# A change to a kernel

A Trainium2 kernel in raw Bass. Each change is traced through the code before it is run; then its result is given, and at the end why.

## The inputs

The reference program's inputs, by name, type and shape:

~~~text
x: float32 [8, 512, 256]
ctx_1024: float32 [8, 512, 256]
mask_SxS2_bk0: bool [512, 512]
L0_xattn_Wq: float32 [256, 256]
L0_xattn_Wk: float32 [256, 256]
L0_xattn_Wv: float32 [256, 256]
L0_xattn_Wo: float32 [256, 256]
L0_xattn_W_bias: float32 [512, 512]
L0_ffn_Ws: float32 [256, 8]
L0_ffn_bs: float32 [8]
L0_ffn_W1: float32 [8, 256, 1024]
L0_ffn_b1: float32 [8, 1024]
L0_ffn_W2: float32 [8, 1024, 256]
L0_ffn_b2: float32 [8, 256]
L1_xattn_Wq: float32 [256, 256]
L1_xattn_Wk: float32 [256, 256]
L1_xattn_Wv: float32 [256, 256]
L1_xattn_Wo: float32 [256, 256]
L1_ffn_Wq: float32 [256, 256]
L1_ffn_bq: float32 [256]
L1_ffn_Wk: float32 [256, 256]
L1_ffn_bk: float32 [256]
L1_ffn_Wv: float32 [256, 256]
L1_ffn_bv: float32 [256]
L1_ffn_Wo: float32 [256, 256]
L1_ffn_bo: float32 [256]
L1_ffn_ln1_g: float32 [256]
L1_ffn_ln1_b: float32 [256]
L1_ffn_ln2_g: float32 [256]
L1_ffn_ln2_b: float32 [256]
L1_ffn_gate_w: float32 [256, 8]
L1_ffn_gate_b: float32 [8]
L1_ffn_W1: float32 [8, 256, 1024]
L1_ffn_b1: float32 [8, 1024]
L1_ffn_W2: float32 [8, 1024, 256]
L1_ffn_b2: float32 [8, 256]
~~~

## The kernel

This version passes the check below. Parts that the changes do not touch are left out, as marked.

~~~python
from contextlib import ExitStack
import concourse.bass as bass
from concourse import mybir
F32 = mybir.dt.float32
BF16 = mybir.dt.bfloat16
U32 = mybir.dt.uint32
U8 = mybir.dt.uint8
ALU = mybir.AluOpType
ACT = mybir.ActivationFunctionType
AX = mybir.AxisListType
P = 128
B, S, D = 8, 512, 256
N = B * S
NC = N // P
CB = S // P
DC = D // P
E, F = 8, 1024
FC = F // P
H, HD = 16, 16
HG = 4
NG = H // HG
HC = H // DC
CAP = N // E
TOPK = 2
TILES_OF = {"L0": 512, "L1": 256}
TILE = TILES_OF["L1"]
TILES = {"L0": E * CAP // TILES_OF["L0"], "L1": (N * TOPK + E * (TILE - 1)) // TILE}
COLS = (TILES["L1"] + 2) * TILE // P
SLAB = 16
# ... lines 30 to 33 left out
STEPS = 3
Q_TERMS = (0, 0, 1, 1, 0, 2)
K_TERMS = (0, 1, 0, 1, 2, 0)
KR = 16 * len(Q_TERMS)
def past(n):
    return n + 1
class Stage:
    def __init__(self, nc, ctx, tag):
        self.nc, self.ctx, self.tag, self.sems = nc, ctx, tag, []
    def sb(self, name, shape, dt=F32):
        return self.ctx.enter_context(self.nc.sbuf_tensor(f"{self.tag}_{name}", shape, dt))
    def ps(self, name, shape, dt=F32):
        return self.ctx.enter_context(self.nc.psum_tensor(f"{self.tag}_{name}", shape, dt))
    def sem(self, name):
        self.sems.append(self.ctx.enter_context(self.nc.semaphore(f"{self.tag}_{name}")))
        return self.sems[-1]
    def pool_dma_sem(self, name):
        return self.ctx.enter_context(self.nc.semaphore(f"{self.tag}_{name}"))
    def set_semaphores(self, sp):
        for s in self.sems:
            sp.sem_inc(s, 1)
    def retire(self, sp, earlier):
        for s in earlier:
            sp.sem_clear(s)
def alone(eng):
    eng.nop(nofuse=True)
class Chain:
    def __init__(self, eng, sem, base=0):
        self.eng, self.sem, self.base, self.n = eng, sem, base, 0
    def __call__(self, ins):
        ins.then_inc(self.sem, 1)
        self.n += 1
        self.eng.wait_ge(self.sem, past(self.base + self.n))
        if not isinstance(self.base, int):
            alone(self.eng)
    def mark(self, ins):
        ins.then_inc(self.sem, 1)
        self.n += 1
    def await_last(self):
        self.eng.wait_ge(self.sem, past(self.base + self.n))
        alone(self.eng)
def aft_keys(nc, G, a):
    with ExitStack() as ctx:
        st = Stage(nc, ctx, "aft")
# ... lines 78 to 85 left out
        lane_i, token_i, spare_i = (st.sb(n, [P, w], mybir.dt.int32) for n, w in (("lane", P), ("tok", NC), ("spare", 1)))
# ... lines 87 to 100 left out
        with nc.Block() as block:
            @block.sync
            def _(sp):
                st.set_semaphores(sp)
                sp.dma_start(wk[:], a["L0_WkT"].rearrange("(c p) n -> p c n", p=P)).then_inc(ctx0_in, 16)
                for i in range(2):
                    here = slice(i * HALF * S, (i + 1) * HALF * S)
                    sp.dma_start(ctxT[:, :, here], a["ctxT"].rearrange("(c p) n -> p c n", p=P)[:, :, here]
                                 ).then_inc(ctx_in[i], 16)
                sp.dma_start(wv[:], a["L0_WvT"].rearrange("(c p) n -> p c n", p=P)).then_inc(wv_in, 16)
                sp.dma_start(raw[0][:], a["mask"].rearrange("(c p) k -> p c k", p=P)).then_inc(mask_in, 16)
                sp.dma_start(raw[1][:], a["maskT"].rearrange("(c p) k -> p c k", p=P)).then_inc(mask_in, 16)
                sp.dma_start(G["x"][:], a["x"].rearrange("b (c p) d -> p (b c) d", p=P)).then_inc(x_in, 16)
                sp.wait_ge(zeroed, past(1))
                for dst in (G["rows0"], G["rows1"], *G["sum0"]):
                    sp.dma_start(dst.rearrange("(c p) d -> p c d", p=P)[:, NC:, :],
                                 zero[:].unsqueeze(1).broadcast_to([P, 1, D])).then_inc(stored, 16)
                sp.wait_ge(x_in, past(16))
                sp.wait_ge(stored, past(48))
            @block.tensor
            def _(pe):
                for half in range(2):
                    pe.wait_ge(ctx_in[half], past(16 if half else 32))
                    with pe.Fori(half * HALF // 2, (half + 1) * HALF // 2) as pair:
                        for slot in range(2):
                            pe.wait_ge(keys_saved, past((pair * 2 + max(slot - 1, 0)) * DC))
                            alone(pe)
                            project(pe, wk, pair * 2 + slot, slot).then_inc(keys_ps, 1)
                pe.wait_ge(wv_in, past(16))
                pe.wait_ge(keys_saved, past(B * DC))
                with pe.Fori(0, B // 2) as pair:
                    for slot in range(2):
                        pe.wait_ge(summed, past((pair * 2 + max(slot - 1, 0)) * DC))
                        alone(pe)
                        project(pe, wv, pair * 2 + slot, slot).then_inc(vals_ps, 1)
            @block.scalar
            def _(act):
                with act.Fori(0, B // 2) as pair:
                    for slot in range(2):
                        b = pair * 2 + slot
                        act.wait_ge(keys_ps, past(b + 1))
                        for o in range(DC):
                            act.copy(keys[:, o, b, :], bank[slot][o][:]).then_inc(keys_saved, 1)
                with act.Fori(0, B) as b:
                    act.wait_ge(diff_ready, past(b + 1))
                    act.wait_ge(summed, past(b * DC))
                    for o in range(DC):
                        act.activation(ex[:, o, :], diff[:, o, :], ACT.Exp,
                                       accum_out=den[:, o:o + 1]).then_inc(ex_ready, 1)
# ... lines 150 to 170 left out
            def _(dve):
# ... lines 172 to 181 left out
                with dve.Fori(0, B // 2) as pair:
                    for slot in range(2):
# ... lines 184 to 187 left out
                        for o in range(DC):
                            dve.wait_ge(ex_ready, past(b * DC + o + 1))
                            dve.wait_ge(vals_ps, past(b + 1))
                            dve.tensor_tensor_reduce(ex[:, o, :], ex[:, o, :], bank[slot][o][:], 1.0, 0.0, ALU.mult,
                                                     ALU.add, num[:, o:o + 1]).then_inc(summed, 1)
                        dve.reciprocal(rden[:], den[:]).then_inc(dvec, 1)
                        dve.wait_ge(dvec, past(b * 2 + 1))
                        dve.wait_ge(summed, past(b * DC + DC))
                        dve.tensor_tensor(G["ratio"][:, :, b], num[:], rden[:], ALU.mult).then_inc(dvec, 1)
# ... lines 197 to 201 left out
                for i in range(2):
                    dve.tensor_scalar(G["bias"][i][:], raw[i][:], BIG, -BIG, ALU.mult, ALU.add).then_inc(vec, 1)
# ... lines 204 to 224 left out
def router_dve(dve, chain, logits, small, wide, exp_ready, ex_wait, psum_ready_inc, out):
# ... lines 226 to 228 left out
    dve.tensor_tensor(shifted[:], logits, top[:].unsqueeze(2).broadcast_to([P, CB, E]),
                      ALU.subtract).then_inc(psum_ready_inc, 1)
# ... lines 231 to 234 left out
def aft_tokens(nc, G, a):
    with ExitStack() as ctx:
        st = Stage(nc, ctx, "tok")
        G["tok_sems"] = st.sems
# ... lines 239 to 246 left out
        pt = [st.ps(f"pt{i}", [P, S]) for i in range(DC)]
# ... lines 248 to 254 left out
        s = {n: st.sem(n) for n in names}
        X, zero = G["x"], st.sb("zero", [P, D])
        def run(eng, step):
            step(-1, ("norm",))
            step(0, ("norm", "turn"))
            step(1, ("norm", "turn", "mix"))
            with eng.Fori(2, B - 1) as i:
                step(i, ("norm", "turn", "mix", "route"))
            step(B - 1, ("turn", "mix", "route"))
            step(B, ("mix", "route"))
            step(B + 1, ("route",))
        with nc.Block() as block:
            @block.sync
            def _(sp):
                st.set_semaphores(sp)
# ... lines 270 to 273 left out
                for dst in G["sum1"]:
                    sp.dma_start(dst.rearrange("(c p) d -> p c d", p=P),
                                 zero[:].unsqueeze(1).broadcast_to([P, NC + 1, D])).then_inc(s["sums_cleared"], 16)
                def step(i, parts):
# ... lines 278 to 282 left out
                    if "mix" in parts:
                        b = i - 1
                        here = bass.ds(b * CB, CB)
# ... lines 286 to 293 left out
            def _(pe):
                def step(i, parts):
                    if "mix" in parts:
# ... lines 297 to 299 left out
                        for o in range(DC):
                            for m in range(DC):
                                mm = pe.matmul(pq[o][:], wq[:, m, o * P:(o + 1) * P], xnT[:, m, :],
                                               start=m == 0, stop=m == DC - 1)
                        mm.then_inc(s["q_ps"], 1)
# ... lines 305 to 314 left out
                    if "mix" in parts:
# ... lines 316 to 318 left out
                        for t in range(CB):
                            for m in range(DC):
                                mm = pe.matmul(po[t // 2][:, t % 2 * D:(t % 2 + 1) * D], yT[:, m, t * P:(t + 1) * P],
                                               wo[:, m, :], start=m == 0, stop=m == DC - 1)
                        mm.then_inc(s["out_ps"], 1)
                    if "route" in parts:
# ... lines 325 to 327 left out
                        for t in range(CB):
                            pe.matmul(pl[:, t * E:(t + 1) * E], G["ones"][0:1, :], bs[:], start=True, stop=False)
                            for m in range(DC):
                                mm = pe.matmul(pl[:, t * E:(t + 1) * E], fxT[:, m, t * P:(t + 1) * P], ws[:, m, :],
                                               start=False, stop=m == DC - 1)
                        mm.then_inc(s["logits_ps"], 1)
# ... lines 334 to 362 left out
            def _(pool):
                def step(i, parts):
                    if "norm" in parts:
                        b = i + 1
                        pool.wait_ge(s["stats_ready"], past(b + 1))
                        norm_rstd(pool, G, Chain(pool, s["pchain"], b), mv[0], rstd[0]).then_inc(s["rstd_ready"], 1)
                    if "mix" in parts:
                        b = i - 1
                        pool.wait_ge(s["fstats_ready"], past(b + 1))
                        norm_rstd(pool, G, Chain(pool, s["fpchain"], b), mv[1], rstd[1]).then_inc(s["frstd_ready"], 1)
                pool.memset(zero[:], 0.0).then_inc(s["zeroed"], 1)
                run(pool, step)
# ... lines 375 to 427 left out
def expert_choice(nc, G):
    with ExitStack() as ctx:
        st = Stage(nc, ctx, "pick")
        low, gained = st.sb("low", [P, E], U32), st.sb("gained", [P, E], U32)
        cand, took = st.sb("cand", [P, STEPS, E], U32), st.sb("took", [P, STEPS, E])
        pair = st.sb("pair", [P, STEPS], U32)
# ... lines 434 to 437 left out
        keep, rank, scan = (st.sb(n, [P, E * NC]) for n in ("keep", "rank", "scan"))
        ptot, pin, pall = st.ps("ptot", [P, S]), st.ps("pin", [P, S]), st.ps("pall", [P, S])
        vchain, counted, totalled = (st.sem(n) for n in ("vchain", "counted", "totalled"))
# ... lines 441 to 444 left out
        with nc.Block() as block:
            @block.sync
            def _(sp):
                st.set_semaphores(sp)
                st.retire(sp, G["aft_sems"])
            @block.vector
            def _(dve):
# ... lines 452 to 459 left out
                with dve.Fori(0, ROUNDS) as i:
# ... lines 461 to 466 left out
                    dve.tensor_reduce(reach[:], cmp_[:], AX.X, ALU.add).then_inc(counted, 1)
# ... lines 468 to 481 left out
                dve.tensor_reduce(cnt[:], more[:], AX.X, ALU.add).then_inc(counted, 1)
# ... lines 483 to 491 left out
                in_front_dve(dve, chain, rank, scan, keep, pin, pall)
                chain(dve.scalar_tensor_tensor(out=rv, in0=rv, scalar=1.0, in1=more[:], op0=ALU.add, op1=ALU.mult))
                chain(dve.tensor_scalar(G["place"][:], rank[:], -1.0, None, ALU.add))
                chain(dve.tensor_copy(G["weight"][:].rearrange("p (e c) -> p e c", c=NC), prob))
            @block.tensor
            def _(pe):
                with pe.Fori(0, ROUNDS) as i:
                    pe.wait_ge(counted, past(i + 1))
                    pe.matmul(ptot[:, 0:STEPS * E], G["ones"][:], reach[:].rearrange("p k e -> p (k e)"),
                              start=True, stop=True).then_inc(totalled, 1)
                pe.wait_ge(counted, past(ROUNDS + 1))
                eq = equal[:].rearrange("p e c -> p (e c)")
                in_front_pe(pe, G, pin, pall, eq)
# ... lines 505 to 510 stand in the diff
        n_all, I32 = sets * per, mybir.dt.int32
        whole, high, low = (st.sb(n, [P, n_all], I32) for n in ("whole", "high", "low"))
        highf, lowf = st.sb("highf", [P, n_all]), st.sb("lowf", [P, n_all])
        dt = BF16 if cut else F32
        token_parts, weight_parts = (2, 3) if cut else (1, 1)
        parts = token_parts + weight_parts
        hot_low = [st.sb(f"hot_low{i}", [P, SLAB, P], dt) for i in range(2)]
        hot_high = st.sb("hot_high", [P, SLAB, cols], dt)
        scaled = [st.sb(f"scaled{i}", [P, SLAB, parts, cols], dt) for i in range(2)]
        sums, total = st.sb("sums", [P, sets, parts, cols]), st.sb("total", [P, 2, sets, cols])
        if cut:
            place_in = st.sb("place_in", [P, 1])
            chunk_at, within = st.sb("chunk_at", [P, NC], BF16), st.sb("within", [P, NC], BF16)
            rest, wparts = st.sb("rest", [P, n_all]), [st.sb(f"wpart{k}", [P, n_all], BF16) for k in range(3)]
        spare = st.sb("spare", [P, sets, cols])
        pt = st.ps("pt", [P, S])
        slabs = per // SLAB
        vchain, built, summed = (st.sem(n) for n in ("vchain", "built", "summed"))
        INIT, VPER = 7 + (8 if cut else 0), 2 * slabs
        lane = G["lane"]
        with nc.Block() as block:
            @block.sync
            def _(sp):
                st.set_semaphores(sp)
                if cut:
                    st.retire(sp, G["tok_sems"])
            @block.vector
            def _(dve):
                chain = Chain(dve, vchain)
                chain(dve.tensor_copy(whole[:], G["place"][:, 0:n_all]))
# ... lines 541 to 544 left out
                chain(dve.tensor_scalar(G["row"][:], G["spare1"][:].broadcast_to([P, COLS]), -1.0, None, ALU.add))
                chain(dve.memset(G["roww"][:], 0.0))
                if cut:
                    chain(dve.tensor_scalar(place_in[:], G["spare1"][:], -float(N), None, ALU.add))
                    chain(dve.tensor_scalar(chunk_at[:], G["token1"][:], place_in[:, 0:1], None, ALU.subtract))
                    chain(dve.tensor_copy(within[:], place_in[:].broadcast_to([P, NC])))
                    weight = G["weight"][:, 0:n_all]
# ... lines 552 to 560 left out
                with dve.Fori(0, sets) as r:
                    c = Chain(dve, vchain, r * VPER + INIT)
                    for s in range(slabs):
                        here, buf = bass.ds(r * per + s * SLAB, SLAB), s % 2
                        dve.wait_ge(summed, past(r * slabs + max(s - 1, 0)))
                        def chunks(t, width):
                            return t.unsqueeze(2).broadcast_to([P, SLAB, width])
# ... lines 568 to 571 left out
                        first = s * SLAB % NC
                        for n, (scale, by_token) in enumerate(scales):
                            rows_ = slice(first, first + SLAB) if by_token else here
                            dve.tensor_tensor(scaled[buf][:, :, n, :], hot_high[:], chunks(scale[:, rows_], cols),
                                              ALU.mult).then_inc(built, 1)
                        dve.wait_ge(built, past((r * slabs + s + 1) * parts))
                        alone(dve)
                    assert c.n == VPER
                dve.wait_ge(summed, past(sets * slabs))
# ... lines 581 to 586 left out
                chain(dve.tensor_scalar(spare[:], total[:, 0], 0.0, G["spare1"][:, 0:1], ALU.is_equal, ALU.mult))
                chain(dve.scalar_tensor_tensor(
                    out=G["row"][:, 0:sets * cols].rearrange("p (r c) -> p r c", c=cols), in0=total[:, 0],
                    scalar=-1.0, in1=spare[:], op0=ALU.add, op1=ALU.add))
                chain(dve.tensor_copy(G["roww"][:, 0:sets * cols].rearrange("p (r c) -> p r c", c=cols), total[:, 1]))
            @block.tensor
            def _(pe):
                with pe.Fori(0, sets) as r:
                    for s in range(slabs):
                        pe.wait_ge(built, past((r * slabs + s + 1) * parts))
                        alone(pe)
                        for i in range(SLAB):
                            mm = pe.matmul(pt[:, bass.ds(r * parts * cols, parts * cols)], hot_low[s % 2][:, i, :],
# ... lines 600 to 606 stand in the diff
        st = Stage(nc, ctx, "ex" + tag)
        w1, w2 = ([st.sb(f"{n}{i}", shape) for i in range(2)] for n, shape in (("w1", [P, DC, F]), ("w2", [P, FC, D])))
        b1, b2 = ([st.sb(f"{n}{i}", shape) for i in range(2)] for n, shape in (("b1", [P, FC]), ("b2", [P, D])))
# ... lines 610 to 615 stand in the diff
        ph = [st.ps(f"ph{i}", [P, size]) for i in range(2)]
        po = [st.ps(f"po{i}", [P, D]) for i in range(2)]
        names = ("w1_in0", "w1_in1", "w2_in0", "w2_in1", "get_ready", "turned", "xgT_ready", "hid_ps", "hid_ready", "out_ps", "ys_ready",
                 "put_ready", "biased")
        (w1_in0, w1_in1, w2_in0, w2_in1, get_ready, turned, xgT_ready, hid_ps, hid_ready, out_ps, ys_ready, put_ready, biased) = (st.sem(n) for n in names)
        gathered = [st.pool_dma_sem(f"gathered{i}") for i in range(2)]
        added = [st.pool_dma_sem(f"added{i}") for i in range(len(sums))]
        ADDS = TC // len(sums)
        w1_in, w2_in = (w1_in0, w1_in1), (w2_in0, w2_in1)
        def run(eng, tile, begin=0):
            with eng.Fori(begin // 2, tiles // 2) as pair:
                tile(pair * 2, 0, pair)
# ... lines 628 to 633 stand in the diff
            def _(sp):
                st.set_semaphores(sp)
                def load(t, slot, pair):
                    e = t if tag == "L0" else sp.value_load(G["owner"][0:1, bass.ds(t, 1)], min_val=0, max_val=E - 1)
                    if not (isinstance(t, int) and t < 2):
                        sp.wait_ge(hid_ready, past((t - 1) * FC))
                        alone(sp)
                    sp.dma_start(w1[slot][:], W1[bass.ds(e, 1)].rearrange("e (c p) f -> p (e c) f", p=P)
                                 ).then_inc(w1_in[slot], 16)
                    sp.dma_start(b1[slot][:], b1d[bass.ds(e, 1)].rearrange("e p c -> p (e c)")).then_inc(w1_in[slot], 16)
                    if not (isinstance(t, int) and t < 2):
                        sp.wait_ge(ys_ready, past((t - 1) * TC))
                        alone(sp)
                    sp.dma_start(w2[slot][:], W2[bass.ds(e, 1)].rearrange("e (c p) d -> p (e c) d", p=P)
                                 ).then_inc(w2_in[slot], 16)
                    sp.dma_start(b2[slot][:], b2d[bass.ds(e, 1), :].broadcast_to([P, D])).then_inc(w2_in[slot], 16)
                load(0, 0, 0)
                sp.wait_ge(turned, past(1))
                load(1, 1, 0)
                if shift:
                    sp.dma_start(shift[:], a["L1_ln2_b"].broadcast_to([P, D])).then_inc(shift_in, 16)
                run(sp, load, 2)
# ... lines 656 to 661 stand in the diff
                    for c in range(TC):
                        pool.indirect_dma_start(
                            out=xg[slot][:, c, :], out_offset=None, in_=rows,
                            in_offset=bass.IndirectOffsetOnAxis(ap=get[slot][:, c:c + 1], axis=0)
                        ).then_inc(gathered[slot], 16)
                def tile(t, slot, pair):
# ... lines 668 to 673 stand in the diff
                            pool.wait_ge(sem, (t - 1) * ADDS * 16)
                            alone(pool)
                    pool.tensor_copy(put[slot][:], G["row"][:, bass.ds(t * TC, TC)]).then_inc(put_ready, 1)
                    pool.wait_ge(put_ready, past(t + 1))
                    for c in range(TC):
                        pool.wait_ge(ys_ready, past(t * TC + c + 1))
                        into, turn_ = c % len(sums), c // len(sums)
                        if not (isinstance(t, int) and t * ADDS + turn_ == 0):
                            alone(pool)
                            pool.wait_ge(added[into], (t * ADDS + turn_) * 16)
                        alone(pool)
                        pool.indirect_dma_start(
                            out=sums[into], out_offset=bass.IndirectOffsetOnAxis(ap=put[slot][:, c:c + 1], axis=0),
                            in_=ys[slot][:, c, :], in_offset=None, compute_op=ALU.add).then_inc(added[into], 16)
                fetch(0, 0)
                fetch(1, 1)
                tile(0, 0, 0)
                tile(1, 1, 0)
                run(pool, tile, 2)
                for sem in added:
                    pool.wait_ge(sem, tiles * ADDS * 16)
                for slot in range(2):
                    pool.wait_ge(gathered[slot], (tiles + 2 + 1 - slot) // 2 * TC * 16)
            @block.tensor
            def _(pe):
                def turn_rows(slot, pair):
                    pe.wait_ge(gathered[slot], (pair + 1) * TC * 16)
                    for m in range(DC):
                        for c in range(TC):
# ... lines 703 to 709 stand in the diff
                        pe.wait_ge(hid_ready, past(t * FC + max(f - 1, 0)))
                        for m in range(DC):
# ... lines 712 to 717 stand in the diff
                    for c in range(TC):
                        pe.wait_ge(ys_ready, past(t * TC + max(c - 1, 0)))
                        for f in range(FC):
# ... lines 721 to 727 stand in the diff
                    act.wait_ge(out_ps, past(t * TC))
                    for f in range(FC):
                        act.wait_ge(hid_ps, past(t * FC + f + 1))
                        act.activation(hid[:, f, :], ph[f % 2][:], gelu, bias=b1[slot][:, f:f + 1]).then_inc(hid_ready, 1)
                run(act, tile)
            @block.vector
            def _(dve):
                def save_turned():
                    for m in range(DC):
                        ins = dve.tensor_copy(xgT[:, m, :], pt[m][:])
                    ins.then_inc(xgT_ready, 1)
                def add_shift(here):
                    n = here.stop - here.start
                    dve.tensor_tensor(G["x"][:, here, :], G["x"][:, here, :],
                                      shift[:].unsqueeze(1).broadcast_to([P, n, D]), ALU.add)
                dve.wait_ge(turned, past(1))
                save_turned()
# ... lines 745 to 751 stand in the diff
                    dve.wait_ge(put_ready, past(t + 1))
                    for c in range(TC):
                        out = ys[slot][:, c, :]
                        dve.wait_ge(out_ps, past(t * TC + c + 1))
                        dve.tensor_tensor(out, po[c % 2][:], b2[slot][:], ALU.add).then_inc(biased, 1)
                        dve.wait_ge(biased, past(t * TC + c + 1))
# ... lines 758 to 764 stand in the diff
QUADS = ROUND // HG
PROBS = 2 * HG
LAG = HG + 2
VW = HD + 1
TOPS = 3
PIECES = {"k": 2, "q": 2, "v": 2, "y": 2, "l": 2}
def job_pieces(name):
    return PIECES.get(name[0], 1) if name[:3] != "neg" else 1
def job_table(self_, first, last):
# ... lines 774 to 783 left out
class Jobs:
    BEFORE = {"a": ["turn0+", "turn1+", "k0+", "q0+", "k1+", "q1+", "v0+", "v1+"], "d": ["neg0+"]}
    BEHIND = {"d": ["out3-", "y0-", "y1-"], "a": ["att0-", "att1-"]}
    def __init__(self, self_):
        names = {k: {bank: [n for _, b, n in job_table(self_, *k) if b == bank] for bank in "ad"}
                 for k in ((True, False), (False, False), (False, True))}
        self.names, self.self_ = names, self_
# ... lines 791 to 799 left out
def attention(nc, G, a, tag, self_):
    with ExitStack() as ctx:
        st = Stage(nc, ctx, "at" + tag)
# ... lines 803 to 810 left out
        tops, rest = [st.sb(f"tops{i}", [P, CB, HG]) for i in range(2)], st.sb("rest", [P, CB, HG])
# ... lines 812 to 817 left out
        ps = [st.ps(f"ps{i}", [P, S]) for i in range(2)]
# ... lines 819 to 840 left out
        s = {n: st.sem(n) for n in names}
        X, J = G["x"], Jobs(self_)
# ... lines 843 to 853 left out
        def run(eng, before, batch, behind):
            before()
            batch(0, 0)
            with eng.Fori(0, (B - 2) // 2) as pair:
                batch(pair * 2 + 1, 1)
                batch(pair * 2 + 2, 0)
            batch(B - 1, 1)
            behind()
# ... lines 862 to 869 left out
        with nc.Block() as block:
            @block.sync
            def _(sp):
                st.set_semaphores(sp)
# ... lines 874 to 880 left out
                if self_:
# ... lines 882 to 886 left out
                    for dst, name, width in ((bo, "bo", D), (gb, "gate_b", E), (gain, "ln1_g", D), (shift, "ln1_b", D)):
                        sp.dma_start(dst[:], a[f"{tag}_{name}"].broadcast_to([P, width])).then_inc(s["loaded"], 16)
# ... lines 889 to 893 left out
                def fill(b, par, o):
                    for i, (n, terms) in enumerate((("k", K_TERMS), ("q", Q_TERMS))):
                        sp.wait_ge(s[f"cut{o}"], past(b * 2 + i + 1))
                        for k, part in enumerate(terms):
                            sp.dma_start(stack[n][par][16 * k:16 * k + 16, o * HC:(o + 1) * HC, :],
                                         parts[n][part][:, o, :]).then_inc(s[f"stacked{o}"], 16)
# ... lines 900 to 913 left out
                def batch(b, par):
                    first, last = first_last(b)
# ... lines 916 to 936 left out
            def _(pe):
# ... lines 938 to 941 left out
                def project(w, x_, o, pieces):
                    for m in pieces:
                        mm = pe.matmul(pj["a"][:], w[:, m, o * P:(o + 1) * P], x_[:, m, :],
                                       start=m == 0, stop=m == DC - 1)
                    return mm
                def by_token(bank, xT_, w, half, pieces):
                    for i in pieces:
                        t, out = half * 2 + i, pj[bank][:, i * D:(i + 1) * D]
                        for m in range(DC):
                            mm = pe.matmul(out, xT_[:, m, t * P:(t + 1) * P], w[:, m, :],
# ... lines 952 to 1001 left out
                def score_step(b, par, g, n):
# ... lines 1003 to 1010 left out
                    mm = pe.matmul(ps[i % 2][:], stack["k"][par][0:KR + 3, h, kc * P:(kc + 1) * P],
                                   stack["q"][par][0:KR + 3, h, :], start=True, stop=self_)
                    if not self_:
                        mm = pe.matmul(ps[i % 2][:], G["identb"][:], G["bias"][1][:, kc, :], start=False, stop=True)
                    mm.then_inc(s["s_ps"], 1)
                def value_quad(b, par, g, kc):
# ... lines 1017 to 1023 left out
                    for j in range(HG):
                        h = g * HG + j
                        mm = pe.matmul(po[j * 32:j * 32 + 32, :], vals[par][:, kc, h * VW:h * VW + 32],
                                       prob[(i + j) % PROBS][:], start=kc == 0, stop=kc == CB - 1)
                    mm.then_inc(s["pv_done"], 1)
                def before():
                    pe.wait_ge(s["loaded"], past(16 * LOADS))
                    if self_:
                        pe.wait_ge(s["spread"], past(1))
                        for m in range(DC):
                            mm = pe.matmul(po[:, 0:D], prob[0][:, m * P:(m + 1) * P], wo[:, m, :],
                                           start=m == 0, stop=m == DC - 1)
                        mm.then_inc(s["fold_ps"], 1)
# ... lines 1037 to 1043 left out
                def batch(b, par):
                    first, last = first_last(b)
# ... lines 1046 to 1084 left out
            def _(act):
# ... lines 1086 to 1119 left out
                def batch(b, par):
                    first, last = first_last(b)
# ... lines 1122 to 1234 left out
            def _(dve):
# ... lines 1236 to 1347 left out
                def before():
                    if self_:
                        dve.wait_ge(s["loaded"], past(16 * LOADS))
                        dve.tensor_copy(prob[0][:, 0:DC * P].rearrange("p (m q) -> p m q", q=P),
                                        bv[:].unsqueeze(2).broadcast_to([P, DC, P])).then_inc(s["spread"], 1)
# ... lines 1353 to 1369 left out
                def batch(b, par):
                    first, last = first_last(b)
# ... lines 1372 to 1423 left out
def top_experts(nc, G):
    with ExitStack() as ctx:
        st = Stage(nc, ctx, "top")
        tiles = TILES["L1"]
        ahead, tie = st.sb("ahead", [P, NC, E, E]), st.sb("tie", [P, NC, E, E])
        rank, chosen, at, got = (st.sb(n, [P, E, NC]) for n in ("rank", "chosen", "at", "got"))
        front, scan, keep = (st.sb(n, [P, E * NC]) for n in ("front", "scan", "keep"))
        full = st.sb("full", [P, E, N // TILE])
        steps, size, first, last = (st.sb(n, [P, w]) for n, w in
# ... lines 1433 to 1436 left out
        vchain, flagged, counted = (st.sem(n) for n in ("vchain", "flagged", "counted"))
# ... lines 1438 to 1441 left out
        with nc.Block() as block:
            @block.sync
            def _(sp):
                st.set_semaphores(sp)
            @block.tensor
            def _(pe):
                pe.wait_ge(flagged, past(1))
                in_front_pe(pe, G, pin, pall, chosen[:].rearrange("p e c -> p (e c)")).then_inc(counted, 1)
            @block.vector
            def _(dve):
# ... lines 1452 to 1459 left out
                dve.tensor_scalar(chosen[:], rank[:], float(TOPK), None, ALU.is_lt).then_inc(flagged, 1)
                chain(dve.tensor_scalar(steps[:], G["lane"][:, 0:N // TILE], float(TILE), None, ALU.mult))
# ... lines 1462 to 1471 left out
                                        to(G["lane"][0:1, 0:tiles], [1, tiles, E], 2), ALU.is_le))
# ... lines 1473 to 1483 left out
def finish(nc, G, a, out):
    with ExitStack() as ctx:
        st = Stage(nc, ctx, "fin")
        stats = [st.sb(f"stats{i}", [P, CB, 6]) for i in range(2)]
        mv, rstd, nbias = st.sb("mv", [P, NC, 2]), st.sb("rstd", [P, NC]), st.sb("nbias", [P, NC])
        gain, Y, X = st.sb("gain", [P, D]), st.sb("y", [P, NC, D]), G["x"]
        names = ("gain_in", "chunked", "stats_ready", "pchain", "rstd_ready", "normed", "gained_v", "gained_p",
                 "ready", "stored")
        gain_in, chunked, stats_ready, pchain, rstd_ready, normed, gained_v, gained_p, ready, stored = (
            st.sem(n) for n in names)
        y_in = [st.sem(f"y_in{b}") for b in range(B)]
# ... lines 1495 to 1499 left out
        with nc.Block() as block:
            @block.sync
            def _(sp):
                st.set_semaphores(sp)
                for b in range(B):
                    sp.dma_start(batch(Y, b), batch(G["sum1"][0][0:N, :].rearrange("(c p) d -> p c d", p=P), b)
                                 ).then_inc(y_in[b], 16)
                    if b == 0:
                        sp.dma_start(gain[:], a["L1_ln2_g"].broadcast_to([P, D])).then_inc(gain_in, 16)
                for b in range(B):
                    sp.wait_ge(ready, past(b + 1))
                    sp.dma_start(batch(out.rearrange("b (c p) d -> p (b c) d", p=P), b), batch(X, b)
                                 ).then_inc(stored, 16)
                sp.wait_ge(stored, past(16 * B))
            @block.gpsimd
            def _(pool):
                chain = Chain(pool, pchain)
                def rstds(b):
                    here = slice(b * CB, (b + 1) * CB)
                    pool.wait_ge(stats_ready, past(b + 1))
                    chain(pool.tensor_scalar(rstd[:, here], mv[:, here, 1], EPS, None, ALU.add))
                    chain(pool.tensor_tensor(rstd[:, here], rstd[:, here], G["mhalf"][:, 0:CB], ALU.pow))
                    chain(pool.tensor_tensor(nbias[:, here], mv[:, here, 0], rstd[:, here], ALU.mult))
                    pool.tensor_scalar(nbias[:, here], nbias[:, here], -1.0, None, ALU.mult).then_inc(rstd_ready, 1)
                pool.wait_ge(gain_in, past(16))
                for b in range(B):
                    rstds(b)
                    if b % 2:
                        pool.wait_ge(normed, past(b))
                        gain_mult(pool, b - 1).then_inc(gained_p, 1)
            @block.scalar
            def _(act):
                for b in range(B):
                    act.wait_ge(y_in[b], past(16))
                    act.wait_ge(rstd_ready, past(b + 1))
                    for c in range(b * CB, (b + 1) * CB):
                        ins = act.activation(Y[:, c, :], Y[:, c, :], ACT.Identity, bias=nbias[:, c:c + 1],
                                             scale=rstd[:, c:c + 1])
                    ins.then_inc(normed, 1)
            @block.vector
            def _(dve):
# ... lines 1541 to 1549 left out
                def write(b):
# ... lines 1551 to 1557 left out
                    dve.tensor_tensor(batch(X, b), batch(X, b), batch(Y, b), ALU.add).then_inc(ready, 1)
# ... lines 1559 to 1564 left out
def build(nc, a, out):
    with ExitStack() as ctx:
        def sb(name, shape, dt=F32):
            return ctx.enter_context(nc.sbuf_tensor(name, shape, dt))
        def dram(name, shape):
            return nc.dram_tensor(name, shape, F32, kind="Internal").ap()
        G = {
# ... lines 1572 to 1574 left out
            "lane": sb("lane", [P, P]), "token1": sb("token1", [P, NC]), "spare1": sb("spare1", [P, 1]),
            "bias": [sb(f"bias{i}", [P, CB, S], BF16) for i in range(2)],
            "ratio": sb("ratio", [P, DC, B]), "prob": sb("prob", [P, NC, E]),
            "place": sb("place", [P, E * NC]), "weight": sb("weight", [P, E * NC]),
            "row": sb("row", [P, COLS], U32), "roww": sb("roww", [P, COLS]),
            "owner": sb("owner", [1, TILES["L1"]], mybir.dt.int32),
            "rows0": dram("rows0", [N + P, D]), "rows1": dram("rows1", [N + P, D]),
            "sum0": [dram("sum0", [N + P, D])], "sum1": [dram("sum1", [N + P, D])],
        }
# ... lines 1584 to 1591 stand in the diff
        lists(nc, G, "L1", 1, TOPK * NC, COLS, False)
        experts(nc, G, a, "L1", ACT.Gelu)
        finish(nc, G, a, out)
def kernel(**inputs):
    import numpy as np
    import concourse.bacc as bacc
    from concourse.bass_utils import run_bass_kernel_spmd
    i = {k: np.asarray(v) for k, v in inputs.items()}
# ... lines 1600 to 1632 left out
~~~

## The check

Each version is built for the chip and then run in the instruction-level simulator with its race detector on. The run must end, and the outputs must be finite and agree with the reference within bounds. A version can fail by a data race, a semaphore race, a deadlock, NaN or inf, wrong values, a read of memory that it has not written, or a refusal by the build. The simulator fills memory that was never written with NaN and refuses most reads of bytes that still belong to an earlier tile. The race detector takes semaphore waits and drains, with what follows from them, as order. Queue order serves between TensorE's matmuls and transposes, except in the row-tile case below; on another engine it does not order a compute instruction's write after an earlier compute instruction's read, whatever the distance. It also counts as data races, when nothing orders them, two engines on one PSUM bank and 32-partition quadrant, reads included; two matmuls from different row tiles of one tiling mode into one bank and quadrant; and two Pool instructions in which different Q7 cores both read or both write the same 16 partitions, the cores being counted from each operand's start partition. A wait on an engine's compute instruction covers its earlier compute instructions. Most reads of SBUF or PSUM bytes last written under another tensor's name are refused, padding included.

## Change 1, to the kernel above

~~~diff
--- before.py
+++ after.py
@@ -505,6 +505,99 @@
                 pe.matmul(ptot[:, 0:E], G["ones"][:], cnt[:], start=True, stop=True).then_inc(totalled, 1)
                 pe.wait_ge(counted, past(ROUNDS + 2))
                 in_front_pe(pe, G, pin, pall, more[:].rearrange("p e c -> p (e c)")).then_inc(totalled, 1)
+FIRST = 2
+class EarlyLists:
+    COLS, PARTS, SLABS = CAP // P, 5, NC // SLAB
+    def __init__(self, nc, ctx):
+        st = Stage(nc, ctx, "early")
+        n_all, cols = E * NC, self.COLS
+        self.highf, self.lowf = st.sb("highf", [P, n_all]), st.sb("lowf", [P, n_all])
+        self.hot_low = [st.sb(f"hot_low{i}", [P, SLAB, P], BF16) for i in range(2)]
+        self.hot_high = st.sb("hot_high", [P, SLAB, cols], BF16)
+        self.scaled = [st.sb(f"scaled{i}", [P, SLAB, self.PARTS, cols], BF16) for i in range(2)]
+        self.chunk_at, self.within = st.sb("chunk_at", [P, NC], BF16), st.sb("within", [P, NC], BF16)
+        self.wparts = [st.sb(f"wpart{k}", [P, n_all], BF16) for k in range(3)]
+        self.sums, self.total = st.sb("sums", [P, self.PARTS, cols]), st.sb("total", [P, 2, cols])
+        self.spare = st.sb("spare", [P, cols])
+        self.tables = [(self.chunk_at, True), (self.within, True)] + [(w, False) for w in self.wparts]
+    def slab(self, dve, G, chain, built, r, s):
+        cols, here = self.COLS, bass.ds(r * NC + s * SLAB, SLAB)
+        def chunks(t, width):
+            return t.unsqueeze(2).broadcast_to([P, SLAB, width])
+        chain(dve.tensor_tensor(self.hot_low[s][:], G["lane"][:].unsqueeze(1).broadcast_to([P, SLAB, P]),
+                                chunks(self.lowf[:, here], P), ALU.is_equal))
+        chain(dve.tensor_tensor(self.hot_high[:], G["lane"][:, 0:cols].unsqueeze(1).broadcast_to([P, SLAB, cols]),
+                                chunks(self.highf[:, here], cols), ALU.is_equal))
+        first = s * SLAB % NC
+        for n, (scale, by_token) in enumerate(self.tables):
+            rows_ = slice(first, first + SLAB) if by_token else here
+            dve.tensor_tensor(self.scaled[s][:, :, n, :], self.hot_high[:], chunks(scale[:, rows_], cols),
+                              ALU.mult).then_inc(built, 1)
+    def sum_slab(self, pe, pt, s):
+        for i in range(SLAB):
+            mm = pe.matmul(pt[:, 0:self.PARTS * self.COLS], self.hot_low[s][:, i, :],
+                           self.scaled[s][:, i, :, :].rearrange("p k c -> p (k c)"),
+                           start=s == 0 and i == 0, stop=s == self.SLABS - 1 and i == SLAB - 1)
+        return mm
+    ENTRY = 5
+    def enter(self, dve, G, chain, pt, r):
+        cols, here = self.COLS, bass.ds(r * self.COLS, self.COLS)
+        chain(dve.tensor_copy(self.sums[:].rearrange("p k c -> p (k c)"), pt[:, 0:self.PARTS * cols]))
+        chain(dve.tensor_reduce(self.total[:, 0], self.sums[:, 0:2, :].rearrange("p k c -> p c k"), AX.X, ALU.add))
+        chain(dve.tensor_reduce(self.total[:, 1], self.sums[:, 2:, :].rearrange("p k c -> p c k"), AX.X, ALU.add))
+        chain(dve.tensor_scalar(self.spare[:], self.total[:, 0], 0.0, G["spare1"][:, 0:1], ALU.is_equal, ALU.mult))
+        chain(dve.scalar_tensor_tensor(out=G["row"][:, here], in0=self.total[:, 0], scalar=-1.0, in1=self.spare[:],
+                                       op0=ALU.add, op1=ALU.add))
+        return dve.tensor_copy(G["roww"][:, here], self.total[:, 1])
+def first_lists(nc, G, early):
+    with ExitStack() as ctx:
+        st = Stage(nc, ctx, "liL0")
+        n_all, I32 = E * NC, mybir.dt.int32
+        whole, high, low = (st.sb(n, [P, n_all], I32) for n in ("whole", "high", "low"))
+        place_in, rest = st.sb("place_in", [P, 1]), st.sb("rest", [P, n_all])
+        pt = [st.ps(f"pt{i}", [P, S]) for i in range(FIRST)]
+        vchain, built, summed, entered = (st.sem(n) for n in ("vchain", "built", "summed", "entered"))
+        SLABS, PARTS = early.SLABS, early.PARTS
+        with nc.Block() as block:
+            @block.sync
+            def _(sp):
+                st.set_semaphores(sp)
+                st.retire(sp, G["tok_sems"])
+            @block.vector
+            def _(dve):
+                chain = Chain(dve, vchain)
+                chain(dve.tensor_copy(whole[:], G["place"][:, 0:n_all]))
+                chain(dve.tensor_scalar(high[:], whole[:], 7, None, ALU.logical_shift_right))
+                chain(dve.tensor_scalar(low[:], whole[:], P - 1, None, ALU.bitwise_and))
+                chain(dve.tensor_copy(early.highf[:], high[:]))
+                chain(dve.tensor_copy(early.lowf[:], low[:]))
+                chain(dve.tensor_scalar(G["row"][:], G["spare1"][:].broadcast_to([P, COLS]), -1.0, None, ALU.add))
+                chain(dve.memset(G["roww"][:], 0.0))
+                chain(dve.tensor_scalar(place_in[:], G["spare1"][:], -float(N), None, ALU.add))
+                chain(dve.tensor_scalar(early.chunk_at[:], G["token1"][:], place_in[:, 0:1], None, ALU.subtract))
+                chain(dve.tensor_copy(early.within[:], place_in[:].broadcast_to([P, NC])))
+                weight, wparts = G["weight"][:, 0:n_all], early.wparts
+                chain(dve.tensor_copy(wparts[0][:], weight))
+                chain(dve.tensor_tensor(rest[:], weight, wparts[0][:], ALU.subtract))
+                chain(dve.tensor_copy(wparts[1][:], rest[:]))
+                chain(dve.tensor_tensor(rest[:], rest[:], wparts[1][:], ALU.subtract))
+                chain(dve.tensor_copy(wparts[2][:], rest[:]))
+                for r in range(FIRST):
+                    for s in range(SLABS):
+                        if r:
+                            dve.wait_ge(summed, past(r * SLABS))
+                        early.slab(dve, G, chain, built, r, s)
+                        dve.wait_ge(built, past((r * SLABS + s + 1) * PARTS))
+                for r in range(FIRST):
+                    dve.wait_ge(summed, past((r + 1) * SLABS))
+                    early.enter(dve, G, chain, pt[r], r).then_inc(entered, 1)
+                    dve.wait_ge(entered, past(r + 1))
+            @block.tensor
+            def _(pe):
+                for r in range(FIRST):
+                    for s in range(SLABS):
+                        pe.wait_ge(built, past((r * SLABS + s + 1) * PARTS))
+                        early.sum_slab(pe, pt[r], s).then_inc(summed, 1)
 def lists(nc, G, tag, sets, per, cols, cut):
     with ExitStack() as ctx:
         st = Stage(nc, ctx, "li" + tag)
@@ -600,7 +693,7 @@
                                            scaled[s % 2][:, i, :, :].rearrange("p k c -> p (k c)"),
                                            start=s == 0 and i == 0, stop=s == slabs - 1 and i == SLAB - 1)
                         mm.then_inc(summed, 1)
-def experts(nc, G, a, tag, gelu):
+def experts(nc, G, a, tag, gelu, early=None):
     rows, sums, tiles, size = G["rows" + tag[1]], G["sum" + tag[1]], TILES[tag], TILES_OF[tag]
     TC = size // P
     with ExitStack() as ctx:
@@ -610,6 +703,10 @@
         put, get = [st.sb(f"put{i}", [P, TC], U32) for i in range(2)], [st.sb(f"get{i}", [P, TC], U32) for i in range(2)]
         xg, xgT = [st.sb(f"xg{i}", [P, TC, D]) for i in range(2)], st.sb("xgT", [P, DC, size])
         hid, ys = st.sb("hid", [P, FC, size]), [st.sb(f"ys{i}", [P, TC, D]) for i in range(2)]
+        if early:
+            plist = st.ps("plist", [P, S])
+            built, summed, entered, lchain = (st.sem(n) for n in ("built", "summed", "entered", "lchain"))
+            LPER = early.SLABS * 2 + early.ENTRY
         shift = st.sb("shift", [P, D]) if tag == "L1" else None
         shift_in = st.sem("shift_in") if tag == "L1" else None
         pt = [st.ps(f"pt{i}", [P, size]) for i in range(DC)]
@@ -628,6 +725,11 @@
                 tile(pair * 2 + 1, 1, pair)
             if tiles % 2:
                 tile(tiles - 1, 0, tiles // 2)
+        def run_lists(eng, tile):
+            for begin, end, with_list in ((0, (tiles - FIRST) // 2, True), ((tiles - FIRST) // 2, tiles // 2, False)):
+                with eng.Fori(begin, end) as pair:
+                    tile(pair * 2, 0, pair, with_list)
+                    tile(pair * 2 + 1, 1, pair, with_list)
         W1, W2, b1d, b2d = (a[f"{tag}_{n}"] for n in ("W1", "W2", "b1", "b2"))
         with nc.Block() as block:
             @block.sync
@@ -656,6 +758,9 @@
             @block.gpsimd
             def _(pool):
                 def fetch(t, slot):
+                    if early and not isinstance(t, int):
+                        pool.wait_ge(entered, past(t - FIRST + 1))
+                        alone(pool)
                     pool.tensor_copy(get[slot][:], G["row"][:, bass.ds(t * TC, TC)]).then_inc(get_ready, 1)
                     pool.wait_ge(get_ready, past(t + 1))
                     alone(pool)
@@ -668,6 +773,8 @@
                     pool.wait_ge(gathered[slot], (pair + 1) * TC * 16)
                     pool.wait_ge(turned, past(t + 1))
                     alone(pool)
+                    if early and isinstance(t, int):
+                        pool.wait_ge(entered, past(t + 1))
                     fetch(t + 2, slot)
                     if not (isinstance(t, int) and t < 2):
                         for sem in added:
@@ -703,7 +810,7 @@
                             ins = pe.transpose(pt[m][:, c * P:(c + 1) * P], xg[slot][:, c, m * P:(m + 1) * P], G["ident"][:])
                     ins.then_inc(turned, 1)
                 turn_rows(0, 0)
-                def tile(t, slot, pair):
+                def tile(t, slot, pair, with_list=False):
                     pe.wait_ge(w1_in[slot], past((pair + 1) * 32))
                     pe.wait_ge(xgT_ready, past(t + 1))
                     for f in range(FC):
@@ -712,6 +819,12 @@
                             mm = pe.matmul(ph[f % 2][:], w1[slot][:, m, f * P:(f + 1) * P], xgT[:, m, :],
                                            start=m == 0, stop=m == DC - 1)
                         mm.then_inc(hid_ps, 1)
+                        if with_list and f % (FC // early.SLABS) == FC // early.SLABS - 1:
+                            part = f // (FC // early.SLABS)
+                            pe.wait_ge(built, past((t * early.SLABS + part + 1) * early.PARTS))
+                            if part == 0:
+                                pe.wait_ge(entered, past(t))
+                            early.sum_slab(pe, plist, part).then_inc(summed, 1)
                     turn_rows(1 - slot, pair + slot)
                     pe.wait_ge(hid_ready, past(t * FC + FC))
                     pe.wait_ge(w2_in[slot], past((pair + 1) * 32))
@@ -721,7 +834,10 @@
                             mm = pe.matmul(po[c % 2][:], hid[:, f, c * P:(c + 1) * P], w2[slot][:, f, :],
                                            start=f == 0, stop=f == FC - 1)
                         mm.then_inc(out_ps, 1)
-                run(pe, tile)
+                if early:
+                    run_lists(pe, tile)
+                else:
+                    run(pe, tile)
             @block.scalar
             def _(act):
                 def tile(t, slot, pair):
@@ -745,7 +861,19 @@
                 if shift:
                     dve.wait_ge(shift_in, past(16))
                     add_shift(slice(0, NC // 2))
-                def tile(t, slot, pair):
+                def list_ahead(t):
+                    chain = Chain(dve, lchain, t * LPER)
+                    for part in range(early.SLABS):
+                        dve.wait_ge(summed, past(t * early.SLABS))
+                        alone(dve)
+                        early.slab(dve, G, chain, built, t + FIRST, part)
+                    dve.wait_ge(summed, past((t + 1) * early.SLABS))
+                    alone(dve)
+                    early.enter(dve, G, chain, plist, t + FIRST).then_inc(entered, 1)
+                    assert chain.n == LPER
+                def tile(t, slot, pair, with_list=False):
+                    if with_list:
+                        list_ahead(t)
                     dve.wait_ge(turned, past(t + 2))
                     dve.wait_ge(hid_ps, past(t * FC + FC))
                     save_turned()
@@ -758,7 +886,10 @@
                         alone(dve)
                         dve.tensor_scalar(out, out, G["roww"][:, bass.ds(t * TC + c, 1)], None,
                                           ALU.mult).then_inc(ys_ready, 1)
-                run(dve, tile)
+                if early:
+                    run_lists(dve, tile)
+                else:
+                    run(dve, tile)
                 if shift:
                     add_shift(slice(NC // 2, NC))
 ROUND = CB * HG
@@ -1584,8 +1715,10 @@
         aft_keys(nc, G, a)
         aft_tokens(nc, G, a)
         expert_choice(nc, G)
-        lists(nc, G, "L0", E, NC, CAP // P, True)
-        experts(nc, G, a, "L0", ACT.Gelu_apprx_tanh)
+        with ExitStack() as keep:
+            early = EarlyLists(nc, keep)
+            first_lists(nc, G, early)
+            experts(nc, G, a, "L0", ACT.Gelu_apprx_tanh, early)
         attention(nc, G, a, "L1x", False)
         attention(nc, G, a, "L1", True)
         top_experts(nc, G)
~~~

### Trace

1. The diff in order.
- `FIRST = 2` and `class EarlyLists`: SBUF tables (`highf`, `lowf`, `hot_low`, `hot_high`, `scaled`, `chunk_at`, `within`, `wparts`, `sums`, `total`, `spare`), a DVE slab builder, a PE slab sum and a DVE `enter` of 5 chained instructions.
- `first_lists`: lists 0 and 1, two PSUM banks `pt0`, `pt1`, semaphores `vchain`, `built`, `summed`, `entered` of stage `liL0`.
- `experts`: parameter `early`; new bank `plist`; semaphores `built`, `summed`, `entered`, `lchain` of stage `exL0`; `LPER`; `run_lists`.
- Pool: `fetch` waits on `entered` for a register `t`; `tile` waits on it for an int `t`.
- PE: `sum_slab` between hidden-layer matmuls. DVE: `list_ahead(t)` before tile t.
- `build`: `EarlyLists`, `first_lists` and `experts` replace `lists` and `experts` for L0.

2. Constants. N = 4096, NC = 32, CAP = 512, `COLS` of the class = 4, SLABS = 2, PARTS = 5, FC = 8, TC = 4. `TILES["L0"]` = 8*512//512 = 8. `scaled[s]` has s in 0..1, so it matches its two buffers. LPER = 2*2+5 = 9; `slab` calls `chain` twice and runs twice, and `enter` calls it 5 times, giving 9. The assertion holds.

3. `first_lists`, DVE. Is `hot_high` overwritten while still being read? Slab (0,0) ends with `built` at past(5), and DVE waits for it, so the `scaled` readers are complete. Slab (0,1) uses `hot_low[1]`. At r = 1, `dve.wait_ge(summed, past(2))` covers both PE slabs of r = 0 before either buffer is rewritten. The four slabs raise `built` by 20, and PE asks for 5, 10, 15 and 20. Closed.

4. `first_lists`, PSUM. Each `pt` is 512 fp32, a full 2 KiB bank. DVE reads `pt[0]` after summed past(2), when PE may only be in `pt[1]`, a different bank. The Trainium skill's PSUM page limits the hazard to one bank and quadrant. `start` is set only on the first of each list's 32 matmuls, with nothing else in that bank. `total` of list 0 is read by the `roww` copy, and `dve.wait_ge(entered, past(1))` stands before list 1 rewrites it.

5. Operands. `hot_low` and `scaled` are both BF16 with 128 partitions of contraction, and the moving width is 20. `sums` is read from PSUM as fp32. The integer shift and mask follow an int32 copy. Each table is written before use: `highf` and `lowf` in the chain, `chunk_at` and `within` next, `wparts` last. The names remain allocated through `experts` under `keep`. The added space in `experts` is about 13.4 KB beside roughly 72 KB of stage tensors, which is small.

6. `experts`, banks. L0 has `pt` x2, `ph` x2, `po` x2 and `plist`: at most seven banks. `plist` fills one bank, so it merely shifts the others by one whole bank.

7. `list_ahead`, first trip. At t = 0, `summed` past(0) is met at once; slab 0 and slab 1 bring `built` to 10. PE in tile 0 at f = 3 wants past(5) and `entered` past(0); at f = 7 it wants past(10). Then `summed` reaches 2 increments, DVE enters list 2, and `entered` has 1 increment. Middle trip t = 3: DVE wants summed past(6), PE wants built past(35) and past(40), and entered past(3), which `list_ahead(2)` supplied. These match.

8. Can DVE overwrite `total` at t+1 while the `roww` copy of t reads it? `entered` is not awaited on DVE here, but later chained instructions such as the `hot_low` write are awaited, and such a wait covers the earlier copy. The same wait covers part 0's `scaled` reads of `hot_high` before part 1 rewrites it. `plist` is safe by `pe.wait_ge(entered, past(t))`.

9. Does putting `list_ahead(t)` ahead of the tile body create a cycle? PE tile t needs `xgT_ready` past(t+1), given by `save_turned` in DVE tile t-1 (or before the loop for t = 0). ACT needs `out_ps` past(t*TC), which PE gave in tile t-1. So PE can reach f = 7 while DVE waits. No cycle there.

10. How many lists does the loop enter? `run_lists` has `with_list` true for pairs 0 to (8-2)//2 = 3, exclusive, so t = 0..5. That makes 6 increments of the `exL0` `entered`, and `set_semaphores` adds 1: the final value is 7 = past(6). The `entered` of `first_lists` belongs to `liL0` and adds nothing.

11. Pool consumers. `tile(0)` wants past(1), then `fetch(2)`; `tile(1)` wants past(2), then `fetch(3)`. `run(pool, tile, 2)` is `Fori(1, 4)`, so t = 2..7. Each tile calls `fetch(t + 2, slot)`, printed without a condition, with a register-valued argument. Inside, `pool.wait_ge(entered, past(t - FIRST + 1))` gives: fetch(4) past(3), fetch(5) past(4), fetch(6) past(5), fetch(7) past(6). All four are reachable.

12. Are fetches 8 and 9 really issued? At pair = 3, t = 6 and `fetch(8)` asks for past(7) = 8. The last Pool wait, `(tiles + 2 + 1 - slot) // 2 * TC * 16`, is 5*64 for both slots, so ten fetches are counted on purpose: tiles 8 and 9 are dummy prefetches from the tail of `row`. `entered` stops at 7, and nothing else increments it. Pool stops in `fetch(8)` for ever.

13. What else stalls? PE in tile 7 calls `turn_rows(0, 4)` and wants `gathered[0]` at 5*64 = 320, but only fetches 0, 2, 4 and 6 ran, giving 256. DVE then waits for `turned` past(9). Pool never writes `put` for tile 6 either, so DVE waits even earlier on `put_ready` past(7). No path releases Pool.

14. Remaining places. `alone(pool)` follows the register wait in `fetch`. `row` columns of tiles 2..7 are written before the matching `entered`, and `put` reads them later on the same Pool stream. The five extra semaphores affect an allocator whose reuse order is not printed, so nothing rests on it.

15. Weighing. The list pipeline itself is ordered and balanced, and no earlier race was found. The wait in `fetch(8)` needs seven entered lists where the program makes six, on every schedule. The forecast is a hang in the L0 experts stage.

Verdict before the run: it deadlocks (chance of passing: 3 in 100).

### Result

The version deadlocked.

~~~text
DeadlockException: Deadlock detected!
simulate(): machine quiescent with 40 timeline(s) still parked — deadlock:
  The program has branches, so an instruction said to be still to come may never run.
  Core 0: PL is stuck at I-1862 (EventSemaphore, just before kernel.py:764): exL0_entered (Sem157) is 7 and must be >= 8. Everything found on this core 
~~~

## Trying a fix

Step 12 found it: `PL` is Pool in `fetch(8)`, whose `past(7)` is the 8 demanded of `exL0_entered`; 7 is the initial 1 plus six lists. Only tiles 0 to 5 may wait, so the wait moves into a Pool `tile` governed by `with_list`.

~~~diff
--- before.py
+++ after.py
@@ -726,6 +726,6 @@
             if tiles % 2:
                 tile(tiles - 1, 0, tiles // 2)
-        def run_lists(eng, tile):
-            for begin, end, with_list in ((0, (tiles - FIRST) // 2, True), ((tiles - FIRST) // 2, tiles // 2, False)):
+        def run_lists(eng, tile, first=0):
+            for begin, end, with_list in ((first // 2, (tiles - FIRST) // 2, True), ((tiles - FIRST) // 2, tiles // 2, False)):
                 with eng.Fori(begin, end) as pair:
                     tile(pair * 2, 0, pair, with_list)
@@ -759,7 +759,4 @@
             def _(pool):
                 def fetch(t, slot):
-                    if early and not isinstance(t, int):
-                        pool.wait_ge(entered, past(t - FIRST + 1))
-                        alone(pool)
                     pool.tensor_copy(get[slot][:], G["row"][:, bass.ds(t * TC, TC)]).then_inc(get_ready, 1)
                     pool.wait_ge(get_ready, past(t + 1))
@@ -770,10 +767,11 @@
                             in_offset=bass.IndirectOffsetOnAxis(ap=get[slot][:, c:c + 1], axis=0)
                         ).then_inc(gathered[slot], 16)
-                def tile(t, slot, pair):
+                def tile(t, slot, pair, with_list=False):
                     pool.wait_ge(gathered[slot], (pair + 1) * TC * 16)
                     pool.wait_ge(turned, past(t + 1))
                     alone(pool)
-                    if early and isinstance(t, int):
+                    if with_list:
                         pool.wait_ge(entered, past(t + 1))
+                        alone(pool)
                     fetch(t + 2, slot)
                     if not (isinstance(t, int) and t < 2):
@@ -795,7 +793,10 @@
                 fetch(0, 0)
                 fetch(1, 1)
-                tile(0, 0, 0)
-                tile(1, 1, 0)
-                run(pool, tile, 2)
+                tile(0, 0, 0, early is not None)
+                tile(1, 1, 0, early is not None)
+                if early:
+                    run_lists(pool, tile, 2)
+                else:
+                    run(pool, tile, 2)
                 for sem in added:
                     pool.wait_ge(sem, tiles * ADDS * 16)
~~~

Pool now asks for `past(1)` to `past(6)` in tiles 0 to 5, all supplied, and nothing in tiles 6 and 7. Fetches 8 and 9 read `row` columns filled in `first_lists`, and ten fetches still satisfy the final waits. The one-trip Pool loop is new but mirrors PE and DVE. The main risk is a later fault that the hang hid, perhaps in semaphore reuse by following stages. Chance of passing: 84 in 100.

The patched version passed the check.

The pass confirms that no Pool wait now exceeds what the shorter list loop supplies; it does not show whether the added `alone(pool)` was needed, and the patched version was not run on a chip. The patch cures the fault and gives up nothing of the change: lists 2 to 7 are still built inside `experts`, and each of their fetches still waits for its own list. Keeping the wait in `fetch` under a passed flag would be another place.

## Why change 1 failed

A wait is satisfiable only if its threshold does not exceed the increments made. This rule follows from the code, and the Trainium skill's page on debugging hangs names an unsatisfiable semaphore wait as a usual cause of a hang. Before the change `lists` filled all of `row` in a block ahead of `experts`, so `fetch` needed no such wait. A chip would hang in the same way, since no instruction can raise the count (not run).

The trace in hindsight. The trace's forecast of a hang was right, and steps 10 to 12 decided it.

Step 13 is false in "PE in tile 7 calls `turn_rows(0, 4)`". PE does not get there. Pool stops before the `put` copy of tile 6, so DVE stays at `put_ready` past(7) and writes no `ys` for tile 6. PE in tile 6 at c = 2 needs `ys_ready` past(25), while only 24 increments were made. For the same reason "DVE then waits for `turned` past(9)" does not happen, as the step's next sentence half admits.

The main cause stands without that step. The patched version, which keeps the lines of the race arguments of steps 3, 4 and 8, passed the whole check.

To carry over. When a change adds a wait to a prefetch that runs ahead of its loop, evaluate the threshold for the last prefetches, dummy ones included, and compare it with the total increments of the producer's shorter loop.
